# A change to a kernel

A Trainium2 kernel in raw Bass. Each change is traced through the code before it is run; then its result is given, and at the end why.

## The inputs

From the reference program:

~~~python
kernel_name = 'mk_xattn_ffn_d1_seqx_r4_b57ee9'
~~~

The reference program's inputs, by name, type and shape:

~~~text
x: float32 [32, 256, 256]
ctx_1024: float32 [32, 256, 256]
fside_Bx1xSxS2_0: float32 [32, 1, 256, 256]
L0_xattn_Wq: float32 [1024, 256]
L0_xattn_Wk: float32 [1024, 256]
L0_xattn_Wv: float32 [1024, 256]
L0_xattn_Wo: float32 [256, 1024]
L0_ffn_input_ids: int32 [2, 128]
L0_ffn_gate_w: float32 [16, 256]
L0_ffn_gate_b: float32 [16]
L0_ffn_w13: float32 [16, 256, 256]
L0_ffn_w2: float32 [16, 256, 128]
L0_ffn_w13_s: float32 [256, 256]
L0_ffn_w2_s: float32 [256, 128]
~~~

## The kernel

This version passes the check below. Parts that the changes do not touch are left out, as marked.

~~~python
from contextlib import ExitStack
import concourse.bass as bass
from concourse import mybir
F32 = mybir.dt.float32
F32R = mybir.dt.float32r
U32 = mybir.dt.uint32
I32 = mybir.dt.int32
BF16 = mybir.dt.bfloat16
ALU = mybir.AluOpType
ACT = mybir.ActivationFunctionType
AXX = mybir.AxisListType.X
P = 128
EPS = 1e-5
TOPK = 4
ROUTE_SCALE = 2.5
BIG = 3.0e38
DMA = 16
# ... lines 18 to 20 left out
BATCH_TOKENS = 256
# ... lines 22 to 24 left out
GROUP_START = [sum(GROUP_BATCHES[:g]) for g in range(GROUPS + 1)]
EARLY = GROUP_START[-1] - 1
SET_BATCHES = 2
SET_TILES = SET_BATCHES * BATCH_TILES
SETS = GROUP_START[-1] // SET_BATCHES
GROUP_SETS = [n // SET_BATCHES for n in GROUP_BATCHES]
FIRST_SET = [start // SET_BATCHES for start in GROUP_START]
# ... lines 32 to 35 left out
def units_filled(s):
    rows = (s - FIRST_SET[group_of(s)] + 1) * SET_BATCHES * BATCH_TOKENS * TOPK
    return ((rows + N_EXPERTS * (P - 1)) // P + 1) // 2
PAIRS_OF = [units_filled(FIRST_SET[g + 1] - 1) for g in range(GROUPS)]
TABLE_COLUMNS = [-(-2 * pairs // P) for pairs in PAIRS_OF]
# ... lines 41 to 45 left out
class Chain:
    def __init__(self, sem):
        self.sem, self.count = sem, 0
# ... lines 49 to 51 left out
    def here(self, eng):
        if self.count:
            eng.wait_ge(self.sem, self.count)
class Ring:
    def __init__(self, make_tensor, make_sem, name, size, shape, dt):
        self.tiles = [make_tensor(f"{name}{i}", shape, dt) for i in range(size)]
        self.sems = [make_sem(f"s_{name}{i}") for i in range(size)]
        self.size = size
    def tile(self, n):
        return self.tiles[n % self.size]
    def sem(self, n):
        return self.sems[n % self.size]
    def wait(self, eng, n):
        eng.wait_ge(self.sem(n), DMA * (n // self.size + 1))
def f32(ap):
    return ap.bitcast(F32)
def split_products(eng, out, left, right, first=True, last=True):
    eng.matmul(out, left[0], right[0], start=first, stop=False)
    eng.matmul(out, left[0], right[1], start=False, stop=False)
    return eng.matmul(out, left[1], right[0], start=False, stop=last)
class Shared:
    def __init__(self, ctx, nc, B, S, D, n_exp):
        def sb(name, shape, dt=F32):
            return ctx.enter_context(nc.sbuf_tensor(name, shape, dt))
        def sem(name):
            return ctx.enter_context(nc.semaphore(name))
        self.ident = sb("ident", [P, P])
# ... lines 79 to 85 stand in the diff
        self.tri, self.ones = sb("tri", [P, P], BF16), sb("ones", [P, P], BF16)
        self.tile_at = sb("tile_at", [P, max(TABLE_COLUMNS)])
        self.warm = sb("warm", [P, 1])
        self.s_tri, self.s_warm = sem("s_tri"), sem("s_warm")
        self.s_scat = [[sem(f"s_scat{g}_{i}") for i in range(2)] for g in range(GROUPS)]
        self.s_xnout = [sem(f"s_xnout{i}") for i in range(2)]
        self.s_ident, self.s_gate = sem("s_ident"), sem("s_gate")
        wv_at = -(-nc.sbuf_base // 32) * 32
        self.wv = [sb("wv" + part, [P, D // P, ATTENTION_WIDTH], F32R) for part in ("_hi", "_lo")]
        at = -(-nc.sbuf_base // 32) * 32
# ... lines 96 to 98 left out
        self.blocks = [nc.alloc_sbuf_tensor_at(f"block{n}", [P, TOPK * D], F32, offset=at + n * block)[:, :]
                       for n in range(len(self.wqk) * D // P * ATTENTION_WIDTH // (TOPK * D))]
# ... lines 101 to 104 left out
        self.raw += [(block[:, 0:D // P * h1], block[:, D // P * h1:D // P * h1 + D]) for block in self.blocks]
        self.x_third = [nc.alloc_sbuf_tensor_at(f"x_third{n}", [P, D // P, S], F32R, offset=wv_at + 4 * ((2 * n + 1) * ATTENTION_WIDTH + 512))
                        for n in range(2)]
        self.gate_third = nc.alloc_sbuf_tensor_at("gate_third", [P, S // P, EXPERT_WIDTH], F32, offset=wv_at + 4 * (512 + D))
# ... lines 109 to 115 stand in the diff
                            for g in range(GROUPS)]
        self.xn_rows = nc.dram_tensor("xn_rows", [EARLY, S, D], F32, kind="Internal").ap()
        self.router = Router(ctx, nc, self)
# ... lines 119 to 134 left out
    def scattered_here(self, eng, b):
        g = sum(b >= start for start in GROUP_START[1:GROUPS])
        turns = (b - GROUP_START[g]) // 2 + 1
        eng.wait_ge(self.s_scat[g][b % 2], BATCH_TILES * TOPK * DMA * turns)
class Router:
    LEAD = N_EXPERTS // 2
    def __init__(self, ctx, nc, shared):
        def sb(what, shape, dt=F32):
            return ctx.enter_context(nc.sbuf_tensor("r_" + what, shape, dt))
        def sem(what):
            return ctx.enter_context(nc.semaphore("r_" + what))
        self.shared = shared
# ... lines 147 to 161 left out
        self.gap, self.kept = sb("gap", [P, N_EXPERTS]), sb("kept", [P, N_EXPERTS])
# ... lines 163 to 167 left out
        self.s_weight, self.s_ended, self.s_slot = sem("weight"), sem("ended"), sem("slot")
        self.chain = Chain(sem("chain"))
        self.placing = Chain(sem("placing"))
# ... lines 171 to 179 left out
    def choose(self, dve, s, k):
# ... lines 181 to 192 left out
        elif k in (3, 4):
# ... lines 194 to 196 left out
        elif k in (5, 6):
# ... lines 198 to 202 left out
        elif k == 8:
            if s >= 2:
                dve.wait_ge(self.s_slot, s - 1)
# ... lines 206 to 243 left out
    PLACE_STEPS = 23
    def place(self, eng, chain, s, k):
        opens = s in FIRST_SET
        rank, count = self.pos[s % 2][:, 0:SET_TILES, :], self.pos[s % 2][:, SET_TILES, :]
        ends, room, following = self.ends[:, s, :], self.room[:, :], self.following[:, :]
        fresh, gap, kept, within = self.fresh[:, :], self.gap[:, :], self.kept[:, :], self.within[:, :, :]
# ... lines 250 to 300 left out
        elif k in (14, 15, 16):
# ... lines 302 to 319 left out
    def tabulate(self, dve, g):
# ... lines 321 to 323 left out
        count, turn, back = (a[:, :] for a in self.passed)
        dve.wait_ge(self.s_slot, FIRST_SET[g + 1])
        for q in range(TABLE_COLUMNS[g]):
# ... lines 327 to 335 left out
            at = sum(TABLE_COLUMNS[:g]) + q
# ... lines 337 to 341 left out
    shared.attention_operands = operands
def emit_attention(nc, shared, block, ident_dram, gate_wT, gate_b, iota, x, ctxT, mask, wqT, wkT, wvT, woT, x2, w13_sT, w2_sT, w13T, w2T):
    B, S, D = x.shape
# ... lines 345 to 347 left out
    NT = S // P
# ... lines 349 to 361 left out
    router = shared.router
# ... lines 363 to 378 left out
    scatter_at, step = {}, 0
# ... lines 380 to 386 left out
    scattered = 1 + max(b for b, t, j in scatter_at.values())
    reload_at = {step - 8: b for step, (b, t, j) in scatter_at.items() if t + j == 0}
    shared.scattered_before = scattered
# ... lines 390 to 395 left out
    with ExitStack() as ctx:
        def sb(name, shape, dt=F32):
            return ctx.enter_context(nc.sbuf_tensor(name, shape, dt))
        def sem(name):
            return ctx.enter_context(nc.semaphore(name))
# ... lines 401 to 418 left out
        def later_weights(g):
            return range(HALF + 2 * g, HALF + 2 * g + 2) if g < LATER_STEPS else ()
# ... lines 421 to 427 stand in the diff
        assert len(s_x2out) == x_in.size
        xn = shared.rows.tile(2)
# ... lines 430 to 458 left out
        sv = Ring(sb, sem, "sv", 2, [P, NT, D], F32)
# ... lines 460 to 466 left out
        s_bn2, s_agg2, s_veps2, s_rstd2, s_xn2 = (sem(n) for n in ("s_bn2", "s_agg2", "s_veps2", "s_rstd2", "s_xn2"))
# ... lines 468 to 477 left out
        s_pj, s_hi, s_pjfree = sem("s_pj"), sem("s_hi"), sem("s_pjfree")
        s_S, s_T, s_PV = sem("s_S"), sem("s_T"), sem("s_PV")
        s_max, s_exp, s_rinv, s_norm = sem("s_max"), sem("s_exp"), sem("s_rinv"), sem("s_norm")
# ... lines 481 to 483 left out
        uses, number = {}, {}
        def use(step, what):
# ... lines 486 to 528 left out
        assert len(V_STEPS) == 2 * NT == len(WO_STEPS)
        def qk_buf(pair):
            return pair % QK_RING
        def half(a):
            return slice(a * DH, (a + 1) * DH)
        def stacked_here(eng, pair, a):
            eng.wait_ge(s_qkst[pair % 2][a], 2 * DMA * (pair // 2 + 1))
        shared.finished = [(s_pj, len(number)), (shared.s_warm, 1), (router.s_weight, SETS - 1), (s_attlo, G // 2)]
        @block.sync
        def _(sp):
            def load_x(n):
                if n < B:
                    if n >= x_in.size:
                        sp.wait_ge(s_x2out[n % x_in.size], DMA * (n // x_in.size))
                        sp.wait_ge(s_xn2, NT * (min(n - x_in.size, EARLY - 1) + 1))
                    sp.dma_start(x_in.tile(n)[:, :, :], x[n].rearrange("(p t) d -> p t d", p=P)).then_inc(x_in.sem(n), DMA)
            def load_context(n):
                if n < B:
                    if n >= c_in.size:
                        sp.wait_ge(s_clo, n - c_in.size + 1)
                    elif n:
                        sp.wait_ge(s_wlo, ways.index(c_in.tile(n)) + 1)
                    sp.dma_start(c_in.tile(n)[:, :, :], ctxT[n].rearrange("(p k) s -> p k s", p=P)).then_inc(c_in.sem(n), DMA)
            def load_mask(n):
                if n < B:
                    if n >= 2:
                        sp.wait_ge(s_max, H * (n - 1))
                    elif n:
                        sp.wait_ge(s_wlo, ways.index(m_in.tile(n)) + 1)
# ... lines 558 to 566 left out
            def stack(pair):
                src, to = qk_sp[qk_buf(pair)], qk_st[pair % 2]
                sp.wait_ge(s_pjfree, number[("q", pair)] + 1)
# ... lines 570 to 577 left out
            def store(b):
                sp.wait_ge(s_pjfree, number[("wo", b, WO_LAST)] + 1)
                sp.dma_start(x2[b].rearrange("(p t) d -> p t d", p=P), x_in.tile(b)[:, :, :]).then_inc(
# ... lines 581 to 589 left out
            def store_normed(b):
                sp.wait_ge(s_xn2, NT * (b + 1))
                sp.dma_start(shared.xn_rows[b].rearrange("(p t) d -> p t d", p=P), xn2[b % 2][:, :, :]).then_inc(
                    shared.s_xnout[b % 2], DMA)
            def load_normed(b):
                sp.wait_ge(shared.s_xnout[b % 2], DMA * (b // 2 + 1))
                if b >= sv.size:
                    shared.scattered_here(sp, b - sv.size)
                sp.dma_start(sv.tile(b)[:, :, :], shared.xn_rows[b].rearrange("(p t) d -> p t d", p=P)).then_inc(sv.sem(b), DMA)
            load_x(0)
            load_context(0)
            sp.dma_start(ident[:, :], ident_dram).then_inc(shared.s_ident, DMA)
# ... lines 602 to 608 left out
            sp.wait_ge(s_wlo, ways.index(x_in.tile(1)) + 1)
# ... lines 610 to 612 left out
            sp.dma_start(shared.gate[:, :, :], gate_wT.rearrange("(k p) e -> p k e", p=P)).then_inc(shared.s_gate, DMA)
            sp.dma_start(shared.gate_b[:, :], gate_b.partition_broadcast(P)).then_inc(shared.s_gate, DMA)
            sp.dma_start(shared.iota[:, :], iota).then_inc(shared.s_gate, DMA)
            for g in steps:
# ... lines 617 to 627 left out
                if h == XN_OUT_STEP and 0 <= b - 2 < EARLY:
# ... lines 629 to 631 left out
                if g == SHARED_STEP - 6:
                    sp.wait_ge(s_clo, B)
                    for m, source in ((0, w13_sT.rearrange("(k p) n -> p k n", p=P)), (1, w2_sT)):
# ... lines 635 to 641 stand in the diff
                        shared.load_weights(sp, n, w13T, w2T)
                if 0 <= g - WEIGHTS_STEP < 4:
                    sp.wait_ge(s_pj, number[("q", B * NP - 1)] + 1)
# ... lines 645 to 653 left out
        def _(pool):
# ... lines 655 to 667 left out
            pool.wait_ge(router.s_lead, router.LEADS)
            def split_context(b):
                if b >= 2:
                    pool.wait_ge(s_pj, max(number[("k", b * NP - NP - 1)], number[("v", b - 2, 2 * NT - 1)]) + 1)
# ... lines 672 to 691 left out
            def apply_norm2(b, t):
                if t == 0:
                    pool.wait_ge(s_rstd2, b + 1)
                    if b >= 2:
                        pool.wait_ge(shared.s_xnout[b % 2], DMA * (b // 2))
                        pool.wait_ge(s_pj, number[("rT", b - 2)] + 1)
                pool.tensor_scalar(xn2[b % 2][:, t, :], x_in.tile(b)[:, t, :], mv2[:, t, 0:1], rstd2[:, t:t + 1],
                                   ALU.subtract, ALU.mult).then_inc(s_xn2, 1)
            def scatter(b, t, j):
                g = sum(b >= start for start in GROUP_START[1:GROUPS])
                if t + j == 0:
                    if b % SET_BATCHES == 0:
                        pool.wait_ge(router.s_slot, b // SET_BATCHES + 1)
# ... lines 705 to 712 left out
            for g in range(G):
# ... lines 714 to 727 left out
                last.then_inc(s_norm, 1)
# ... lines 729 to 738 left out
                for s, k in place_at.get(g, ()):
                    if k == 0:
                        pool.wait_ge(s_pjfree, number[("rk", s)] + 1)
# ... lines 742 to 747 left out
        def _(pe):
# ... lines 749 to 818 left out
            def scores(g):
# ... lines 820 to 824 left out
                for t in range(NT):
                    at = slice(t * P, (t + 1) * P)
# ... lines 827 to 838 left out
            def values(g):
                pair, a = divmod(g, 2)
                b, j = divmod(pair, NP)
                pe.wait_ge(s_ptlo, g + 1)
                if a == 0 and j % (NP // 2) == 0:
                    pe.wait_ge(s_pjfree, number[("v", b, NT - 1 if j == 0 else 2 * NT - 1)] + 1)
                if g >= 2:
                    pe.wait_ge(s_sum, g - 1)
                for k in range(NT):
                    for part in range(2):
                        last = pe.matmul(pV[g % 2][:, 0:S], V[:, k, j, 2 * a:2 * a + 2, :],
                                         PT[g % PT_RING][part][:, k, :], start=k + part == 0, stop=k == NT - 1 and part == 1)
                last.then_inc(s_PV, 1)
# ... lines 852 to 956 left out
        def _(dve):
# ... lines 958 to 984 left out
            def lo_part(what):
                kind, n = what[0], what[1]
                ps = pj[number[what] % 2]
                if kind == "lg":
                    dve.wait_ge(s_pj, number[what] + 1)
                    turn, at = divmod(n, SET_BATCHES)
# ... lines 991 to 1033 left out
                last.then_inc(s_pjfree, 1)
            def inverse_sums(g):
                r = g % E_RING
                dve.wait_ge(s_exp, g + 1)
                if g >= E_RING:
                    dve.wait_ge(s_norm, g - E_RING + 1)
# ... lines 1040 to 1050 left out
            for g in steps:
                b, h = divmod(g, H)
                if 0 <= g < G:
                    r = g % E_RING
                    dve.wait_ge(s_S, g + 1)
                    if g < E_RING:
                        dve.wait_ge(s_wlo, ways.index(E[g]) + 1)
                    if h == 0:
                        m_in.wait(dve, b)
                    if g >= E_RING:
                        dve.wait_ge(s_T, g - E_RING + 1)
# ... lines 1062 to 1107 left out
                if g == SHARED_STEP + 1:
                    dve.wait_ge(shared.s_swhi, 1)
                    for at, source in ((slice(0, 2 * EXPERT_WIDTH), c_in.tiles[0]), (slice(2 * EXPERT_WIDTH, None), shared.gate)):
                        dve.tensor_tensor(shared.sw13[1][:, :, at], source[:, :, :], f32(shared.sw13[0][:, :, at]), ALU.subtract)
                    dve.tensor_tensor(shared.sw2[1], c_in.tiles[1][:, 0, :], f32(shared.sw2[0]), ALU.subtract).then_inc(shared.s_swlo, 1)
# ... lines 1113 to 1123 left out
def emit_experts(nc, shared, block, x2, w13T, w2T, out):
    B, S, D = x2.shape
    N_EXP = w13T.shape[0]
    INTER = w2T.shape[1]
    NT, NK = S // P, D // P
    H1 = 2 * INTER
# ... lines 1130 to 1141 stand in the diff
            units.append(("sorted", g, k))
            while len(waiting) > ENDING and first_c[g] + k + 1 >= sorted_before(waiting[0] // SET_BATCHES) + 4 * (waiting[0] % SET_BATCHES) + 2:
                units.append(("dense", waiting.pop(0)))
    units += [("dense", b) for b in waiting]
    units.insert(LATE_AT, ("dense", LAST))
    assert count_of("dense", units) == B
    U = len(units)
    at_dense = {u[1]: i for i, u in enumerate(units) if u[0] == "dense"}
    at_sorted = {first_c[u[1]] + u[2]: i for i, u in enumerate(units) if u[0] == "sorted"}
# ... lines 1151 to 1167 stand in the diff
            scatter_at.setdefault(at + n * BATCH_STEPS // (NT * TOPK), []).append((b, n // TOPK, n % TOPK))
        at += BATCH_STEPS
    COMBINE = 4
    TILE_STEPS, LAST_STEPS, LANDED = 2.0, 1.2, 7
# ... lines 1172 to 1179 stand in the diff
        from_step = start + take
    gather_at = {}
    for n, step in enumerate(gather_of):
        gather_at.setdefault(step, []).append(n)
    PARK, SUM = "park", "sum"
    uses = []
    for b in range(B):
        i, first, last = at_dense[b], gather_of[b * NT], gather_of[b * NT + 1]
        if b in PARKED:
            uses.append((i + 3, i + 6, PARK, b))
            uses.append((first + 1, last + COMBINE + 2, SUM, b))
        else:
            uses.append((min(i + 3, first + 1), max(i + 6, last + COMBINE + 2), SUM, b))
    uses.sort()
    use_of = {u[2:]: n for n, u in enumerate(uses)}
    joins = {b: b not in PARKED for b in range(B)}
    loads_at, stores_at = {}, {}
    for n, (load, store, kind, b) in enumerate(uses):
# ... lines 1198 to 1212 stand in the diff
    def is_last(i):
        return is_a("dense", i) and units[i][1] == LAST
    def works(i):
        return 0 <= i < U and units[i][0] != "none"
    def worked(i):
        return sum(u[0] != "none" for u in units[:max(i, 0)])
    def sorted_number(i):
        return first_c[units[i][1]] + units[i][2]
# ... lines 1221 to 1224 left out
    with ExitStack() as ctx:
        def sb(name, shape, dt=F32):
            return ctx.enter_context(nc.sbuf_tensor(name, shape, dt))
        def sem(name):
            return ctx.enter_context(nc.semaphore(name))
        def pair_of(name, shape):
            return sb(name + "_hi", shape, F32R), sb(name + "_lo", shape, F32R)
        sorted_rows = shared.sorted_rows
        expert_rows = [nc.dram_tensor(f"expert_rows{g}", [2 * PAIRS_OF[g] * P, D], F32, kind="Internal").ap()
                       for g in range(GROUPS)]
        w13 = pair_of("w13", [P, N_EXP, NK, H1])
# ... lines 1236 to 1258 stand in the diff
        xT = [pair_of(f"exT{n}", [P, NK, S]) for n in range(2)] + [shared.x_third]
        gate_act = [sb(f"gate_act{n}", [P, NT, INTER]) for n in range(2)] + [shared.gate_third]
        NXT, NGA = len(xT), len(gate_act)
        hT = [pair_of(f"ehT{n}", [P, NT, P]) for n in range(2)] + [shared.hidden_third]
        NHT = len(hT)
        NYS = 3
        YS_BLOCK = 4
# ... lines 1266 to 1276 stand in the diff
        expert_of = sb("expert_of", [1, 2 * first_c[-1]], I32)
        pT = [ctx.enter_context(nc.psum_tensor(f"epT{n}", [P, NK, S], F32)) for n in range(2)]
        pG = [ctx.enter_context(nc.psum_tensor(f"epG{n}", [P, NT, H1], F32)) for n in range(2)]
# ... lines 1280 to 1284 left out
        s_norm = sem("e_norm")
        VARIANCE, INVERSE, SHIFT, NORMED = 1, 2, 3, 4
        s_T, s_xhi, s_xlo = sem("e_T"), sem("e_xhi"), sem("e_xlo")
# ... lines 1288 to 1290 left out
        s_rank, s_placed = sem("e_rank"), sem("e_placed")
# ... lines 1292 to 1299 left out
        def activated_free(eng, i):
# ... lines 1301 to 1303 left out
            elif earlier:
                eng.wait_ge(s_hlo, worked(earlier[-1]) + 1)
            elif worked(i) == NGA - 1:
                eng.wait_ge(s_w2lo, 1)
        def hidden_here(eng, i):
            if is_sorted(i):
                eng.wait_ge(s_hT, turned(i) + 1)
            else:
                eng.wait_ge(s_hid, worked(i) + 1)
# ... lines 1313 to 1316 left out
        def gate_part(i):
            return pG[worked(i) % 2][:, :, 0:INTER] if is_sorted(i) else pG[worked(i) % 2][:, 0, :].rearrange("p (t q) -> p t q", t=NT)
        def up_part(i):
            return pG[worked(i) % 2][:, :, INTER:H1] if is_sorted(i) else pG[worked(i) % 2][:, 1, :].rearrange("p (t q) -> p t q", t=NT)
        def split13(e, part):
            return w13[part][:, e, :, :]
        def split2(e, part):
            return w2[part][:, e, :]
# ... lines 1325 to 1331 stand in the diff
            for n in range(2):
                shared.scattered_here(eng, scattered - 1 - n)
                shared.cleared_here(eng, SETS - 1 - n)
        @block.sync
        def _(sp):
            def load_weights(e, held):
                sp.wait_ge(s_w13lo, held + 1)
                sp.wait_ge(s_w2lo, held + 1)
                shared.load_weights(sp, e, w13T, w2T)
# ... lines 1341 to 1365 stand in the diff
            def store_acc(use):
                kind, b = uses[use][2:]
# ... lines 1368 to 1371 left out
                sp.dma_start(rows_of(out[b] if kind == SUM else x2[b]), acc[acc_of[use]][:, :, :]).then_inc(s_accout[acc_of[use]], DMA)
            def load_sorted(i):
                g, k = units[i][1:]
                c = sorted_number(i)
                if k == 0:
# ... lines 1377 to 1384 stand in the diff
            def store_sorted(i):
                g, k = units[i][1:]
# ... lines 1387 to 1389 left out
                sp.dma_start(rows_of(expert_rows[g][(k - 1) * S:(k + 1) * S, :]), ys[q % NYS][:, :, :]).then_inc(s_yst[q % NYS], DMA)
            def load_to_scatter(b):
# ... lines 1392 to 1397 stand in the diff
                sp.wait_ge(router.s_ended, g + 1)
                for q in range(TABLE_COLUMNS[g]):
                    n, at = min(P, 2 * PAIRS_OF[g] - q * P), 2 * first_c[g] + q * P
                    column = sum(TABLE_COLUMNS[:g]) + q
# ... lines 1402 to 1408 stand in the diff
                    spread_experts(0)
                for e, held in again_at.get(i, ()):
                    load_weights(e, held)
                if i == TABLE_AT + 1:
                    spread_experts(1)
                if is_a("sorted", i + 6) and sorted_number(i + 6) % 2 == 0:
                    load_sorted(i + 6)
                if is_a("sorted", i - 5) and sorted_number(i - 5) % 2:
                    store_sorted(i - 5)
                for b in fetch_at.get(i, ()):
                    load_to_scatter(b)
                for use in stores_at.get(i, ()):
                    store_acc(use)
# ... lines 1422 to 1428 stand in the diff
            pool.memset(mhalf[:, :], -0.5).then_inc(s_const, 1)
            pool.wait_ge(s_const, 1)
            def inverse_std():
                pool.wait_ge(s_norm, VARIANCE)
                pool.tensor_tensor(rstd[:, :], veps[:, :], mhalf[:, :], ALU.pow).then_inc(s_norm, 1)
# ... lines 1434 to 1438 left out
            def keep_pace(i):
                if worked(i - 4):
                    pool.wait_ge(s_y, worked(i - 4))
            def scatter(b, t, j):
                g = sum(b >= start for start in GROUP_START[1:GROUPS])
                n = b - scattered
                if t + j == 0:
                    if b % SET_BATCHES == 0:
                        pool.wait_ge(router.s_slot, b // SET_BATCHES + 1)
                        shared.cleared_here(pool, b // SET_BATCHES)
                    if b == LAST:
                        pool.wait_ge(s_norm, NORMED)
                    else:
                        pool.wait_ge(s_toscat[n % 2], DMA * (n // 2 + 1))
                rows = xn_last if b == LAST else to_scatter[n % 2]
                pool.indirect_dma_start(
                    out=sorted_rows[g], out_offset=bass.IndirectOffsetOnAxis(ap=shared.slot[:, b * NT + t, j:j + 1], axis=0),
                    in_=rows[:, t, :], in_offset=None).then_inc(shared.s_scat[g][b % 2], DMA)
            def gather(n, j):
                s = n // SET_TILES
                g = group_of(s)
                if j == 0:
                    if n % SET_TILES == 0:
                        for r in range(NYS):
                            stored = [q for q in range(sorted_before(s) // 2) if q % NYS == r]
                            pool.wait_ge(s_yst[r], DMA * len(stored))
                    if n == 0:
                        pool.wait_ge(s_w13lo, N_EXP)
                        pool.wait_ge(s_w2lo, N_EXP)
                    if n >= NCB:
                        pool.wait_ge(s_cadd, n - NCB + 1)
                pool.indirect_dma_start(
# ... lines 1471 to 1480 stand in the diff
                    scatter(b, t, j)
                for n, j in gathers_at.get(i, ()):
                    gather(n, j)
        @block.tensor
        def _(pe):
            def transposed(i):
                u = units[i]
                if is_last(i):
                    pe.wait_ge(s_norm, NORMED)
                    rows = xn_last
                elif u[0] == "dense":
                    m = before_last.index(u[1])
                    pe.wait_ge(s_xln[m % NLN], DMA * (m // NLN + 1))
                    rows = x_ln[m % NLN]
                else:
                    c = sorted_number(i)
                    q = c // 2
                    pe.wait_ge(s_xg[q % NXG], DMA * (q // NXG + 1))
                    rows = xg[q % NXG][:, quad_tiles(c), :]
                w = worked(i)
                if w >= 2:
                    pe.wait_ge(s_xlo, w - 1)
                for t in range(NT):
                    for k in range(NK):
                        last = pe.transpose(pT[w % 2][:, k, t * P:(t + 1) * P], rows[:, t, k * P:(k + 1) * P], shared.ident[:, :])
                last.then_inc(s_T, 1)
            experts = {}
            def gate_up(i):
                u, w = units[i], worked(i)
# ... lines 1510 to 1512 left out
                if u[0] == "dense":
                    if i == 0:
                        pe.wait_ge(shared.s_swlo, 1)
# ... lines 1516 to 1519 left out
                    if is_last(i):
                        pe.wait_ge(s_placed, 1)
# ... lines 1522 to 1526 left out
                else:
# ... lines 1528 to 1532 left out
                    if k2 % 2 == 0:
                        _, values = nc.values_load_multi_w_load_instructions(
# ... lines 1535 to 1544 left out
            def hidden_T(i):
# ... lines 1546 to 1548 left out
                if earlier:
                    pe.wait_ge(s_hlo, worked(earlier[-1]) + 1)
                elif hidden_at(i) is pR:
                    pe.wait_ge(s_placed, 2)
# ... lines 1553 to 1574 left out
            for i in STEPS:
# ... lines 1576 to 1583 left out
                for s, at in LATE_RANKS.items():
                    if i == at:
                        router.ranks(pe, s, pR).then_inc(s_rank, 1)
        @block.scalar
        def _(act):
            ATTENTION_INPUT_FROM = 6
            def weight_hi(e):
                shared.weights_here(act, e)
                if e == ATTENTION_INPUT_FROM:
                    for n in range(4):
                        act.wait_ge(shared.s_rows_out[n], DMA * (B // 4))
                a = shared.raw_weights(e)[0]
                act.activation(split13(e, 0), a, ACT.Copy).then_inc(s_whi, 1)
            def x_hi(i):
                w = worked(i)
                act.wait_ge(s_T, w + 1)
# ... lines 1600 to 1609 left out
            def keep_logits(i):
                w = worked(i)
                act.wait_ge(s_GU, w + 1)
                act.activation(router.sc[SET % 2][:, NT:2 * NT, :], pR[:, 0:NT * N_EXP].rearrange("p (t e) -> p t e", t=NT), ACT.Copy).then_inc(s_lg, 1)
# ... lines 1614 to 1655 left out
        def _(dve):
# ... lines 1657 to 1664 left out
            def statistics():
                dve.wait_ge(s_xlast, DMA)
# ... lines 1667 to 1672 left out
                dve.tensor_scalar(veps[:, :], mv[:, :, 1], EPS, None, ALU.add).then_inc(s_norm, 1)
            def shift():
                dve.wait_ge(s_norm, INVERSE)
                dve.scalar_tensor_tensor(nmr[:, :], mv[:, :, 0], -1.0, rstd[:, :], ALU.mult, ALU.mult).then_inc(s_norm, 1)
# ... lines 1677 to 1693 left out
            def add_shared(i):
                b = units[i][1]
                use = dense_use(b)
# ... lines 1697 to 1701 left out
            def combine(n, part):
                b, t = divmod(n, NT)
                use = use_of[SUM, b]
# ... lines 1705 to 1713 left out
                dve.wait_ge(s_cg[n % NCB], TOPK * DMA * (n // NCB + 1))
                if joins[b] and at_dense[b] + 5 <= gather_of[n] + COMBINE:
                    dve.wait_ge(s_yde, turn_of[b] + 1)
                if t == 0:
                    acc_here(dve, use)
                    dve.wait_ge(router.s_weight, b // SET_BATCHES + 1)
# ... lines 1720 to 1727 left out
            for i in STEPS:
# ... lines 1729 to 1739 left out
                for n in gather_at.get(i - COMBINE, ()):
                    combine(n, 0)
                for e in weights_at.get(i, ()):
                    weight_lo(e)
                if works(i):
# ... lines 1745 to 1751 stand in the diff
                        router.choose(dve, SET, k)
                for turn, (s, at) in enumerate(LATE_RANKS.items()):
                    if i == at:
# ... lines 1755 to 1762 stand in the diff
                    router.tabulate(dve, 1)
                for n in gather_at.get(i - COMBINE, ()):
                    combine(n, 1)
def program(nc, ins, out):
    B, S, D = ins["x"].shape
    n_exp = ins["gate_wT"].shape[1]
    x2 = nc.dram_tensor("x_plus_attention", [B, S, D], F32, kind="Internal").ap()
    comb = nc.dram_tensor("combination_weights", [B, n_exp, S], F32, kind="Internal").ap()
    with ExitStack() as ctx:
        shared = Shared(ctx, nc, B, S, D, n_exp)
# ... lines 1773 to 1775 left out
def kernel(**inputs):
# ... lines 1777 to 1794 left out
    ins = {n: nc.dram_tensor(f"in_{n}", a.shape, mybir.dt.from_np(a.dtype), kind="ExternalInput").ap()
# ... lines 1796 to 1800 left out
~~~

## The check

Each version is built for the chip and then run in the instruction-level simulator with its race detector on. The run must end, and the outputs must be finite and agree with the reference within bounds. A version can fail by a data race, a semaphore race, a deadlock, NaN or inf, wrong values, a read of memory that it has not written, or a refusal by the build. The simulator fills memory that was never written with NaN and refuses most reads of bytes that still belong to an earlier tile.

## Change 1, to the kernel above

~~~diff
--- before.py
+++ after.py
@@ -79,7 +79,7 @@
         self.gate = sb("gate", [P, D // P, n_exp])
         self.gate_b = sb("gate_b", [P, n_exp])
         self.iota = sb("iota", [P, n_exp])
-        self.rows = Ring(sb, sem, "rows", 3, [P, S // P, D], F32)
+        self.rows = Ring(sb, sem, "rows", 5, [P, S // P, D], F32)
         self.slot = sb("slot", [P, B * S // P, TOPK], U32)
         self.weight = sb("weight", [P, B * S // P, TOPK])
         self.ended = sb("ended", [P, sum(TABLE_COLUMNS)], I32)
@@ -109,7 +109,8 @@
         self.sw13 = [w[:, :, 0:2 * EXPERT_WIDTH + n_exp] for w in self.wv]
         self.hidden_third = [w[:, :, 288:288 + P] for w in self.wv]
         self.sw2 = [w[:, 0, 512:512 + D] for w in self.wv]
-        self.s_first_rows, self.s_sw, self.s_swhi, self.s_swlo = (sem(n) for n in ("s_first_rows", "s_sw", "s_swhi", "s_swlo"))
+        self.s_sw, self.s_swhi, self.s_swlo = (sem(n) for n in ("s_sw", "s_swhi", "s_swlo"))
+        self.s_first_rows = [sem(f"s_first_rows{n}") for n in range(3)]
         self.s_rows_out = [sem(f"s_rows_out{i}") for i in range(4)]
         self.s_zero = [sem(f"s_zero{n}") for n in range(2)]
         self.sorted_rows = [nc.dram_tensor(f"sorted_rows{g}", [2 * PAIRS_OF[g] * P, D], F32, kind="Internal").ap()
@@ -421,7 +422,9 @@
         def wo_weight(g):
             return W_V + g - WO_FROM if 0 <= g - WO_FROM < W_O - W_V else None
         ident = shared.ident
-        x_in = Ring(sb, sem, "x_in", 4, [P, NT, D], F32)
+        def x_tile(name, shape, dt):
+            return {"x_in0": shared.rows.tile(3), "x_in1": shared.rows.tile(4)}.get(name) or sb(name, shape, dt)
+        x_in = Ring(x_tile, sem, "x_in", 4, [P, NT, D], F32)
         c_in = Ring(sb, sem, "c_in", 2, [P, NK, S], F32)
         m_in = Ring(sb, sem, "m_in", 2, [P, NT, S], F32)
         s_x2out = shared.s_rows_out
@@ -635,7 +638,13 @@
                         to = c_in.tiles[m][:, 0, :] if m else c_in.tiles[m][:, :, :]
                         sp.dma_start(to, source).then_inc(shared.s_sw, DMA)
                     sp.wait_ge(s_pj, number[("xT", B - 1)] + 1)
-                    sp.dma_start(xn[:, :, :], shared.xn_rows[0].rearrange("(p t) d -> p t d", p=P)).then_inc(shared.s_first_rows, DMA)
+                    sp.dma_start(xn[:, :, :], shared.xn_rows[0].rearrange("(p t) d -> p t d", p=P)).then_inc(shared.s_first_rows[0], DMA)
+                    for n in range(2):
+                        kept = B - x_in.size + n
+                        sp.wait_ge(s_x2out[n], DMA * (kept // x_in.size + 1))
+                        sp.wait_ge(s_xn2, NT * (kept + 1))
+                        sp.dma_start(x_in.tile(n)[:, :, :], shared.xn_rows[n + 1].rearrange("(p t) d -> p t d", p=P)).then_inc(
+                            shared.s_first_rows[n + 1], DMA)
                 if g == WEIGHTS_STEP - 4:
                     sp.wait_ge(s_pj, number[("v", B - 1, 2 * NT - 1)] + 1)
                     for n in range(2):
@@ -1130,12 +1139,12 @@
     LAST = B - 1
     router = shared.router
     assert B == GROUP_START[-1] and N_EXP == N_EXPERTS and S == BATCH_TOKENS and EARLY == LAST
-    PARKED, LATE_AT = [0, 1, 2, LAST], 5
+    PARKED, LATE_AT = [0, 1, 2, LAST], 8
     units = [("dense", b) for b in PARKED if b != LAST]
     first_c = [sum(PAIRS_OF[:g]) for g in range(GROUPS + 1)]
     def sorted_before(s):
         return first_c[group_of(s)] + units_filled(s)
-    ENDING = 5
+    ENDING = 10
     waiting = [b for b in range(B) if b not in PARKED]
     for g in range(GROUPS):
         for k in range(PAIRS_OF[g]):
@@ -1151,17 +1160,19 @@
     in_turn = [u[1] for u in units if u[0] == "dense"]
     turn_of = {b: m for m, b in enumerate(in_turn)}
     before_last = [b for b in in_turn if b != LAST]
-    CHOOSE_AT = LATE_AT + 1
+    SPLIT_STEPS = 12
+    CHOOSE_AT = SPLIT_STEPS - 1
     LATE_RANKS = {SETS - 2: 0, SETS - 1: CHOOSE_AT + 9}
-    LATE_PLACES = 4
+    LATE_PLACES, POOL_PLACES = 3, 2
     LATE_STEPS = -(-router.PLACE_STEPS // LATE_PLACES)
+    POOL_STEPS = -(-router.PLACE_STEPS // POOL_PLACES)
     TABLE_AT = LATE_RANKS[SETS - 1] + LATE_STEPS + 1
     scattered = shared.scattered_before
     BATCH_STEPS, SCATTER_FROM = 4, 10
     scatter_at, fetch_at, at = {}, {}, SCATTER_FROM
     for b in range(scattered, B):
         if b // SET_BATCHES in LATE_RANKS:
-            at = max(at, LATE_RANKS[b // SET_BATCHES] + LATE_STEPS + 2)
+            at = max(at, LATE_RANKS[b // SET_BATCHES] + (LATE_STEPS if b // SET_BATCHES == SETS - 1 else POOL_STEPS) + 2)
         if b != LAST:
             fetch_at.setdefault(at - 3, []).append(b)
         for n in range(NT * TOPK):
@@ -1172,8 +1183,8 @@
     gather_of, gathers_at, from_step = [], {}, float(at)
     for n in range(B * NT):
         s = n // SET_TILES
-        take = LAST_STEPS if s == SETS - 1 else TILE_STEPS
         start = max(from_step, at_sorted[sorted_before(s) - 1] + LANDED)
+        take = LAST_STEPS if start >= U else TILE_STEPS
         gather_of.append(int(start))
         for j in range(TOPK):
             gathers_at.setdefault(int(start + j * take / TOPK), []).append((n, j))
@@ -1198,15 +1209,16 @@
         loads_at.setdefault(load, []).append(n)
         stores_at.setdefault(store, []).append(n)
     assert all(pairs % 2 == 0 for pairs in PAIRS_OF)
-    NACC = 7
+    NACC, LATER, IN_BLOCKS = 12, 3, 4
+    LATER_FROM = max(scatter_at) + 3
     STEPS = range(-6, max(stores_at) + 1)
     weights_at = {}
     for e in range(N_EXP):
-        weights_at.setdefault(e * 10 // N_EXP - 1, []).append(e)
+        weights_at.setdefault(e * SPLIT_STEPS // N_EXP - 1, []).append(e)
     again_at = {}
     for e in range(len(shared.raw), N_EXP):
         held = shared.raw_slot(e)
-        again_at.setdefault(held * 10 // N_EXP, []).append((e, held))
+        again_at.setdefault(held * SPLIT_STEPS // N_EXP, []).append((e, held))
     SET = SETS - 1
     def is_a(kind, i):
         return 0 <= i < U and units[i][0] == kind
@@ -1236,23 +1248,25 @@
         w2 = pair_of("w2", [P, N_EXP, D])
         assert H1 == 2 * EXPERT_WIDTH
         sw13, sw2 = shared.sw13, shared.sw2
-        x_ln = [shared.rows.tile(2), sb("x_ln3", [P, NT, D])] + [shared.rows.tile(n) for n in range(2)]
+        x_ln = [shared.rows.tile(n) for n in (2, 3, 4, 0)]
         NLN = len(x_ln)
-        s_xln = [shared.s_first_rows] + [sem(f"e_xln{n}") for n in range(1, NLN)]
+        READY = len(shared.s_first_rows)
+        s_xln = shared.s_first_rows + [sem(f"e_xln{n}") for n in range(READY, NLN)]
         xn_last = sb("xn_last", [P, NT, D])
         s_xlast = sem("e_xlast")
         s_toscat = [sem(f"e_toscat{n}") for n in range(2)]
         acc_of, acc_turn = [], []
-        free_at = {n: n - NACC - 100 if n >= 2 else -100 for n in range(NACC)}
+        free_at = {n: LATER_FROM if n >= NACC - LATER else SPLIT_STEPS + 1 if n < IN_BLOCKS else n - NACC - 100 for n in range(NACC)}
         for load, store, kind, b in uses:
             n = min((n for n in range(NACC) if free_at[n] <= load), key=lambda n: free_at[n])
             acc_turn.append(acc_of.count(n))
             acc_of.append(n)
             free_at[n] = store
         blocks = shared.blocks
-        acc = [blocks[7][:, n * NT * D:(n + 1) * NT * D].rearrange("p (t d) -> p t d", d=D) for n in range(2)]
-        acc += [sb(f"acc{n}", [P, NT, D]) for n in range(2, NACC)]
-        s_accin, s_accout = [sem(f"e_accin{n}") for n in range(NACC)], [sem(f"e_accout{n}") for n in range(NACC)]
+        acc = [blocks[7 - n // 2 * 4][:, n % 2 * NT * D:(n % 2 + 1) * NT * D].rearrange("p (t d) -> p t d", d=D) for n in range(IN_BLOCKS)]
+        KEPT_ROWS = NACC - LATER - 1
+        acc += [sb(f"acc{n}", [P, NT, D]) for n in range(IN_BLOCKS, KEPT_ROWS)] + [shared.rows.tile(1)]
+        s_accin, s_accout = [sem(f"e_accin{n}") for n in range(NACC - LATER)], [sem(f"e_accout{n}") for n in range(NACC - LATER)]
         NXG = 3
         xg = [sb(f"xg{n}", [P, QUAD_TILES, D]) for n in range(NXG)]
         s_xg = [sem(f"e_xg{n}") for n in range(NXG)]
@@ -1266,11 +1280,17 @@
         raw_in = {n: max(e for e in range(N_EXP) if shared.raw_slot(e) == len(shared.wv) + n) for n in range(len(blocks))}
         ys = [blocks[YS_BLOCK + n].rearrange("p (t d) -> p t d", d=D) for n in range(NYS)]
         s_yst = [sem(f"e_yst{n}") for n in range(NYS)]
-        NCB = 4
+        NCB = 3
         cbuf = [blocks[n].rearrange("p (j d) -> p j d", d=D) for n in range(NCB)]
         s_cg = [sem(f"e_cg{n}") for n in range(NCB)]
-        x_last = xg[NXG - 1][:, 0:NT, :]
         to_scatter = [sb(f"to_scatter{n}", [P, NT, D]) for n in range(2)]
+        x_last = to_scatter[1]
+        acc += [xn_last] + to_scatter
+        s_accin += [s_xlast] + s_toscat
+        s_accout += shared.s_rows_out[0:LATER]
+        loaded_before = [0] * (NACC - LATER) + [DMA] + [DMA * len(range(scattered + n, LAST, 2)) for n in range(2)]
+        stored_before = [0] * (NACC - LATER) + [DMA * B // len(shared.s_rows_out)] * LATER
+        assert len(acc) == NACC and LATER_FROM > LATE_AT
         st6, mv = sb("est", [P, NT, 6]), sb("emv", [P, NT, 2])
         veps, rstd, nmr = (sb(f"e{what}", [P, NT]) for what in ("veps", "rstd", "nmr"))
         mhalf = sb("emhalf", [P, NT])
@@ -1325,7 +1345,8 @@
         def dense_use(b):
             return use_of[PARK if b in PARKED else SUM, b]
         def acc_here(eng, use):
-            eng.wait_ge(s_accin[acc_of[use]], DMA * (acc_turn[use] + 1))
+            n = acc_of[use]
+            eng.wait_ge(s_accin[n], loaded_before[n] + DMA * (acc_turn[use] + 1))
         def attention_done(eng):
             for what, count in shared.finished:
                 eng.wait_ge(what, count)
@@ -1341,25 +1362,32 @@
             def load_last():
                 sp.wait_ge(shared.s_rows_out[LAST % 4], DMA * (LAST // 4 + 1))
                 sp.dma_start(x_last[:, :, :], rows_of(x2[LAST])).then_inc(s_xlast, DMA)
+            def xn_stored(b):
+                sp.wait_ge(shared.s_xnout[b % 2], DMA * (b // 2 + 1))
             def load_dense(b):
                 m = before_last.index(b)
                 if m >= NLN:
                     sp.wait_ge(s_T, worked(at_dense[before_last[m - NLN]]) + 1)
-                if m in (2, 3):
-                    kept = EARLY - 1 - (EARLY - 1 - m) % 2
-                    sp.wait_ge(shared.s_xnout[m % 2], DMA * (kept // 2 + 1))
+                if m == READY:
+                    xn_stored(EARLY - 1 - (EARLY - 1) % 2)
                 sp.wait_ge(shared.s_xnout[b % 2], DMA * (b // 2 + 1))
                 sp.dma_start(x_ln[m % NLN][:, :, :], rows_of(shared.xn_rows[b])).then_inc(s_xln[m % NLN], DMA)
             def load_acc(use):
                 kind, b = uses[use][2:]
-                if acc_of[use] < 2 and acc_turn[use] == 0:
+                if acc_of[use] < IN_BLOCKS and acc_turn[use] == 0:
                     sp.wait_ge(s_w13lo, N_EXP)
                     sp.wait_ge(s_w2lo, N_EXP)
+                if acc_of[use] >= NACC - LATER and acc_turn[use] == 0:
+                    for b2 in (LAST - 1, LAST):
+                        shared.scattered_here(sp, b2)
+                    sp.wait_ge(s_T, worked(at_dense[LAST]) + 1)
+                if acc_of[use] == KEPT_ROWS and acc_turn[use] == 0:
+                    xn_stored(EARLY - 1 - EARLY % 2)
                 if acc_turn[use]:
-                    sp.wait_ge(s_accout[acc_of[use]], DMA * acc_turn[use])
+                    sp.wait_ge(s_accout[acc_of[use]], stored_before[acc_of[use]] + DMA * acc_turn[use])
                 summed = use_of.get((PARK, b)) if kind == SUM else None
                 if summed is not None:
-                    sp.wait_ge(s_accout[acc_of[summed]], DMA * (acc_turn[summed] + 1))
+                    sp.wait_ge(s_accout[acc_of[summed]], stored_before[acc_of[summed]] + DMA * (acc_turn[summed] + 1))
                 else:
                     sp.wait_ge(shared.s_rows_out[b % 4], DMA * (b // 4 + 1))
                 sp.dma_start(acc[acc_of[use]][:, :, :], rows_of(x2[b])).then_inc(s_accin[acc_of[use]], DMA)
@@ -1377,8 +1405,6 @@
                     for b in (GROUP_START[g + 1] - 2, GROUP_START[g + 1] - 1):
                         shared.scattered_here(sp, b)
                 q = c // 2
-                if q == NXG - 1:
-                    sp.wait_ge(s_norm, NORMED)
                 if q >= NXG:
                     sp.wait_ge(s_T, worked(at_sorted[2 * (q - NXG) + 1]) + 1)
                 sp.dma_start(xg[q % NXG][:, :, :], rows_of(sorted_rows[g][k * S:(k + 2) * S, :])).then_inc(s_xg[q % NXG], DMA)
@@ -1392,6 +1418,8 @@
                 n = b - scattered
                 if n >= 2:
                     shared.scattered_here(sp, b - 2)
+                elif n == 1:
+                    sp.wait_ge(s_norm, NORMED)
                 sp.wait_ge(shared.s_xnout[b % 2], DMA * (b // 2 + 1))
                 sp.dma_start(to_scatter[n % 2][:, :, :], rows_of(shared.xn_rows[b])).then_inc(s_toscat[n % 2], DMA)
             def spread_experts(g):
@@ -1402,7 +1430,7 @@
                     sp.dma_start(expert_of[0:1, at:at + n], shared.ended[0:n, column:column + 1]).then_inc(s_et[g], DMA)
             attention_done(sp)
             for i in STEPS:
-                if is_a("dense", i + 5) and not is_last(i + 5) and i + 5:
+                if is_a("dense", i + 5) and not is_last(i + 5) and before_last.index(units[i + 5][1]) >= READY:
                     load_dense(units[i + 5][1])
                 if i == -2:
                     load_last()
@@ -1422,7 +1450,7 @@
                 for use in loads_at.get(i, ()):
                     load_acc(use)
             for n in range(NACC):
-                sp.wait_ge(s_accout[n], DMA * acc_of.count(n))
+                sp.wait_ge(s_accout[n], stored_before[n] + DMA * acc_of.count(n))
         @block.gpsimd
         def _(pool):
             attention_done(pool)
@@ -1471,10 +1499,16 @@
                     out=cbuf[n % NCB][:, j, :], out_offset=None, in_=expert_rows[g][0:units_filled(s) * S, :],
                     in_offset=bass.IndirectOffsetOnAxis(ap=shared.slot[:, n, j:j + 1], axis=0)).then_inc(s_cg[n % NCB], DMA)
             for i in STEPS:
-                if i == LATE_AT - 4:
+                if i == LATE_AT - 6:
                     inverse_std()
                 for e in weights_at.get(i, ()):
                     split_second(e)
+                at = i - LATE_RANKS[SETS - 2] - 1
+                if 0 <= at < POOL_STEPS:
+                    if at == 0:
+                        pool.wait_ge(s_placed, 1)
+                    for k in range(POOL_PLACES * at, min(POOL_PLACES * (at + 1), router.PLACE_STEPS)):
+                        router.place(pool, router.placing, SETS - 2, k)
                 if i in scatter_at or i in gathers_at:
                     keep_pace(i)
                 for b, t, j in scatter_at.get(i, ()):
@@ -1745,7 +1779,7 @@
                     hidden(i)
                 if works(i - 2):
                     hidden_lo(i - 2)
-                if is_last(i + 5):
+                if is_last(i + 7):
                     statistics()
                 if 0 <= i - CHOOSE_AT < (router.SET_STEPS + 1) // 2:
                     for k in range(2 * (i - CHOOSE_AT), min(2 * (i - CHOOSE_AT) + 2, router.SET_STEPS)):
@@ -1755,8 +1789,9 @@
                         dve.wait_ge(s_rank, turn + 1)
                         router.keep_ranks(dve, s, pR).then_inc(s_placed, 1)
                         dve.wait_ge(s_placed, turn + 1)
-                        dve.wait_ge(router.s_slot, s)
-                    if 0 < i - at <= LATE_STEPS:
+                        if s == SETS - 1:
+                            dve.wait_ge(router.s_slot, s)
+                    if s == SETS - 1 and 0 < i - at <= LATE_STEPS:
                         for k in range(LATE_PLACES * (i - at - 1), min(LATE_PLACES * (i - at), router.PLACE_STEPS)):
                             router.place(dve, router.chain, s, k)
                 if i == TABLE_AT:
~~~

### Trace

**Step 1, the hunks.**
1. `shared.rows` grows from 3 to 5 tiles.
2. `s_first_rows` becomes a list of three semaphores.
3. `x_in0` and `x_in1` become rows tiles 3 and 4.
4. Three batches of normed rows are preloaded in the attention.
5. `LATE_AT` goes 5 to 8 and `ENDING` 5 to 10.
6. `SPLIT_STEPS` = 12, `CHOOSE_AT` = 11, and the places split into `LATE_PLACES` = 3 and `POOL_PLACES` = 2.
7. `take` follows `start >= U`.
8. `NACC` = 12, with four accumulators in blocks and three `LATER`.
9. `x_ln` is tiles 2, 3, 4, 0. `acc` gains rows tile 1, `xn_last` and `to_scatter`.
10. `NCB` = 3, and `x_last` is `to_scatter[1]`.
11. The loads change their waits.
12. The pool places set SETS-2. `statistics` moves to LAST-7, `inverse_std` to `LATE_AT - 6`.

**Step 2, space.** Two tiles enter `Shared` and two leave the attention: net 0. In the experts part rows gain two; `x_ln3` goes, and the separate `acc` tiles fall from five (2..6) to four (4..7). Net 0 again. Semaphores: +2 in rows, +2 first_rows, -2 xln, +4 accin/accout, -1 cg. Five more against the 256 on the core, of which some are reserved; the full total is not printed.

**Step 3, names and lengths.** `Ring` calls `make_tensor("x_in0", ...)`, so the dictionary hits with the same shape. `acc` has 4 + 4 + 1 + 1 + 2 = 12 entries, and `KEPT_ROWS` = 8 is rows tile 1. `s_accin` is 9 + 3, `s_accout` 9 + 3. Lengths agree with `NACC`.

**Step 4, the preload.** Are tiles 3 and 4 free when `xn_rows[1]` and `[2]` arrive? `kept` = B-4+n. `stored_before` uses DMA*B//4, so B must be a multiple of 4, and then `kept % 4` = n. The waits are `s_x2out[n]` at its last count for that slot (store landed) and `s_xn2 >= NT*(kept+1)` (pool read finished, itself behind the statistics). B-3 is below EARLY = B-1, so that count is reached.

Do the DRAM rows exist? `load_normed` on this same queue waits on `s_xnout` for each batch; the lines that fill `scatter_at`, from which `reload_at` is made, are left out, but the early batches belong long before the last ones. Could the wait need a `store` issued later on sp? `store(B-3)` must precede SHARED_STEP-6. Neither position is printed. The neighbouring waits require the last context and `xT` of B-1, so this is late, but the distance stays open.

**Step 5, x_ln order.** LAST sits at unit 8, so `before_last` starts 0, 1, 2 and matches the preload. `s_xln[0..2]` get 16 each. m = 3 goes to tile 0 behind `xn_stored(EARLY-1-(EARLY-1)%2)`; EARLY is odd, so that is the last even batch. m = 4 waits `s_T` and expects 32. Rows tile 1 waits for EARLY-1-EARLY%2 = EARLY-2, the last odd batch. PE reads of both are behind `attention_done`.

**Step 6, x_last in to_scatter[1].** It is loaded at step -2. `load_to_scatter` for n = 1 waits `NORMED`; `xg` loses the matching wait because it no longer holds x_last. Statistics run at step 1, the inverse at 2, and the fetch of n = 1 comes no earlier than step 11. The step of `shift` is left out; it must precede the transposes of unit 8. No circle shows.

**Step 7, pool placing.** Step 0: PE ranks, DVE `keep_ranks`, `s_placed` = 1. Steps 1..12: pool waits `s_placed` 1 and does 2 places a step, 12*2 >= 23. It used `router.placing` in attention, so its chain count continues, and the semaphore waits between dependent Pool instructions come with it. Is the scratch shared with DVE's place of SETS-1? DVE at step 20 keeps `wait_ge(router.s_slot, s)` = SETS-1, reached only after the pool's set. The removed wait for SETS-2 guarded pool against DVE; both are now pool, behind its chain. `choose` for SETS-1 waits `s_slot` at s-1 at k = 8, as it did beside pool placing in the attention. PSUM stays with DVE's `keep_ranks`.

**Step 8, schedule.** SETS-2 scatters no earlier than 0+12+2 = 14. `LATE_STEPS` = 8, so places run at 21..28, table at 29, SETS-1 scatters from 30 to 37. Would the first unit of group 1 come too early? The group sizes are hidden; `x` has 32 batches, but a smaller trial with 16 batches, 16 experts and groups of 8 gives 40 pairs, and that unit near 46. sp reaches its load at 40, while pool step 37 needs only `s_y` of `worked(33)`. No cycle there.

**Step 9, accumulators.** Under the same sizes, U = 96 and dense 5..14 stand at 86..95. Their uses load at 59, 63, 67, ... 95 and store from 92 on. At 91 nine are live, and LATER_FROM is 40, so `min` over slots is not empty. Early parks use slots 4..7 (free at -108 and after).

Blocks: 7 and 3 for `acc`, 4..6 for `ys`, 0..2 for `cbuf`. Disjoint. The `acc` blocks open at 13; the last split is at step 10, and sp waits both counts at N_EXP. `ys` waits through `raw_in`, whose slots are hidden: slower splits could delay it, and an ACT writer ahead of its own `weight_hi` would hang. Ten raw slots and 16 experts reuse six; those are blocks 0..3, 6 and 7, which leaves 4 and 5 with early experts and 6 with expert 14.

**Step 10, LATER accumulators.** First use waits scatters of LAST-1 and LAST; their two parity counts cover LAST-2 as well, hence both `to_scatter` tiles and `xn_last`. PE's read is covered by `s_T` of LAST. `s_toscat` base counts range(scattered+n, LAST, 2), exactly its earlier loads. `s_rows_out` base is 16*B/4. Could a store's increment meet an older wait? Stores there follow gathers that waited for all splits, and expert 6's `weight_hi` waited for all of `s_rows_out`. Ordered.

**Step 11, NCB = 3.** `gather(n)` waits combine n-3. At two steps per tile that combine is two steps earlier. At 1.2 it may be in the same or next DVE step, but only after U, where DVE needs no later gather. It stalls, then proceeds. A batch's `acc` load at first+1 precedes its combine at first+4.

**Step 12, weighing.** Every reuse has a closing wait. The riskiest access is the preload into `x_in.tile(n)`, closed by `sp.wait_ge(s_x2out[n], DMA * (kept // x_in.size + 1))` and the `s_xn2` wait. The leftover risk is a hang, from that wait on sp's own store or from hidden step positions such as `hidden_at` on pR and the split waits of sorted units. No fault is shown, so a pass is forecast.

Verdict before the run: it passes the check (chance of passing: 71 in 100).

### Result

The version failed with a data race.

~~~text
PsumBankConflict: PSUM bank conflict (core 0): PE WRITE(epT1) and the earlier DVE READ(pj1) both use PSUM bank 1, partitions 0-31, and nothing orders them: the earlier instruction is DVE instruction #5151 and engine PE is only synchronized with DVE instructions through #5150.
Prior Instruction I-40924 : DVE TensorTensor wait:S[s_pjfree]>=887 out=[dt.float32@x_in3_set+256:[[512, 128], [1, 256]]] in=[dt.float32@pj1_set:[[512, 128], [1, 256]], dt.float32@x_in3_set+256:[[512, 128], [1, 256]]] op=AluOpType.add  update:S[s_pjfree]++1
Current Instruction I-42917 :  PE Matmult wait:S[s_first_rows1]>=16 out=[dt.float32@epT1_set:[[512, 128], [1, 128]]] in=[dt.float32@ident_set:[[128, 128], [1, 128]], dt.float32@rows3_set:[[512, 128], [1, 128]]] start_tensor_calc=True stop_tensor_calc=True is_transpose=True tile_size=(128, 128) tile_position=(0, 0) 
~~~

## Trying a fix

The message sets PE's transpose into `epT1`, waiting only for `s_first_rows1` at 16, against DVE #5151, the addition from `pj1` into `x_in3` that raises `s_pjfree` after a wait at 887; PE knows DVE through #5150. Both use bank 1. `shared.finished` holds `s_pj`, which counts products made, and no `s_pjfree`, which counts reads of `pj` ended. Before the change unit 1's rows came from `load_dense`, issued by `sp` after `attention_done(sp)` and likely after its last `store`, which waits for `s_pjfree`. The three-semaphore preload sends unit 1, and unit 2, without that. The repair must order PE's first writes after the last `pj` read. Putting the count in `shared.finished` and waiting for it before the first transpose covers all three preloaded units and every engine that calls `attention_done`.

~~~diff
--- before.py
+++ after.py
@@ -537,5 +537,5 @@
         def stacked_here(eng, pair, a):
             eng.wait_ge(s_qkst[pair % 2][a], 2 * DMA * (pair // 2 + 1))
-        shared.finished = [(s_pj, len(number)), (shared.s_warm, 1), (router.s_weight, SETS - 1), (s_attlo, G // 2)]
+        shared.finished = [(s_pj, len(number)), (s_pjfree, len(number)), (shared.s_warm, 1), (router.s_weight, SETS - 1), (s_attlo, G // 2)]
         @block.sync
         def _(sp):
@@ -1519,4 +1519,6 @@
         def _(pe):
             def transposed(i):
+                if worked(i) == 0:
+                    attention_done(pe)
                 u = units[i]
                 if is_last(i):
~~~

Unit 0's transpose now waits for the full `s_pjfree` count, and the `epT1` write follows it on PE, so DVE #5151 is ordered. No space or semaphore is added. The count assumes one increment for each entry of `number`, as `lo_part` and the printed waits suggest; a missing last increment would hang. The other waits already hold `sp` and `pool`, so they are reachable in the attention. A later fault in the large schedule change may have been hidden, which is the larger risk. Chance of passing: 77 in 100.

The patched version stopped with an error in the simulator.

~~~text
RuntimeError: Attempt to update semaphore #200 e_chain but uncleared and last updated by s_chi
~~~

### A second try, on top of the first

The run shows the bank conflict gone and a second fault that it hid. Semaphore #200, `e_chain` of the experts part, is updated while it still carries the value from `s_chi`, likely a semaphore of the attention released with its `ExitStack`. Likely the experts part first receives unused numbers, and ran out of them. The change adds two semaphores in `rows`, two in `s_first_rows`, and in the experts part four for `s_accin` and `s_accout`, less two in `s_xln` and one in `s_cg`: five more. The repair must give back at least five. On one accumulator load and store strictly alternate: the store follows DVE's wait for the load, and the next load waits for the store. One semaphore can count both, at 32 a turn, which frees nine.

~~~diff
--- before.py
+++ after.py
@@ -1267,5 +1267,7 @@
         KEPT_ROWS = NACC - LATER - 1
         acc += [sb(f"acc{n}", [P, NT, D]) for n in range(IN_BLOCKS, KEPT_ROWS)] + [shared.rows.tile(1)]
-        s_accin, s_accout = [sem(f"e_accin{n}") for n in range(NACC - LATER)], [sem(f"e_accout{n}") for n in range(NACC - LATER)]
+        s_accin = [sem(f"e_acc{n}") for n in range(NACC - LATER)]
+        s_accout = list(s_accin)
+        acc_step = [2 * DMA] * (NACC - LATER) + [DMA] * LATER
         NXG = 3
         xg = [sb(f"xg{n}", [P, QUAD_TILES, D]) for n in range(NXG)]
@@ -1347,5 +1349,5 @@
         def acc_here(eng, use):
             n = acc_of[use]
-            eng.wait_ge(s_accin[n], loaded_before[n] + DMA * (acc_turn[use] + 1))
+            eng.wait_ge(s_accin[n], loaded_before[n] + acc_step[n] * acc_turn[use] + DMA)
         def attention_done(eng):
             for what, count in shared.finished:
@@ -1385,8 +1387,8 @@
                     xn_stored(EARLY - 1 - EARLY % 2)
                 if acc_turn[use]:
-                    sp.wait_ge(s_accout[acc_of[use]], stored_before[acc_of[use]] + DMA * acc_turn[use])
+                    sp.wait_ge(s_accout[acc_of[use]], stored_before[acc_of[use]] + acc_step[acc_of[use]] * acc_turn[use])
                 summed = use_of.get((PARK, b)) if kind == SUM else None
                 if summed is not None:
-                    sp.wait_ge(s_accout[acc_of[summed]], stored_before[acc_of[summed]] + DMA * (acc_turn[summed] + 1))
+                    sp.wait_ge(s_accout[acc_of[summed]], stored_before[acc_of[summed]] + acc_step[acc_of[summed]] * (acc_turn[summed] + 1))
                 else:
                     sp.wait_ge(shared.s_rows_out[b % 4], DMA * (b // 4 + 1))
@@ -1451,5 +1453,5 @@
                     load_acc(use)
             for n in range(NACC):
-                sp.wait_ge(s_accout[n], stored_before[n] + DMA * acc_of.count(n))
+                sp.wait_ge(s_accout[n], stored_before[n] + acc_step[n] * acc_of.count(n))
         @block.gpsimd
         def _(pool):
~~~

Nine fewer semaphores against five more leaves the total four below the version that passed, so no number of the attention should be handed out again. Each load reaches 32 times the turn plus 16 and each store the next multiple of 32; the three `LATER` accumulators keep their separate counts. A left-out wait on `s_accin` or `s_accout` would break this. That the numbers ran out is inferred, and a further fault may stand behind this one. Chance of passing: 66 in 100.

The patched version passed the check.

The run confirms both patches together; the chip was not tried, and neither the second patch nor `s_pjfree` in `shared.finished` was tested alone. The full `s_pjfree` count in `shared.finished` adds more order than unit 1 needs. The shared accumulator counts add no wait. "The repair must give back at least five" is unproven: the total is not printed. The reuse of released numbers was a guess at left-out lines.

## Why change 1 failed

The rule for the first fault: two engines may use one PSUM bank and quadrant only in an order that a semaphore carries. For `w` = 1 `transposed` has no `s_xlo` wait, so its printed wait is for the rows alone. Before the change that was enough, because `store` does `sp.wait_ge(s_pjfree, number[("wo", b, WO_LAST)] + 1)` on the queue that later issued `load_dense(1)`.

The PSUM page of the Trainium skill says a TensorE write and a VectorE read on one bank and quadrant raise `PSUM_COLLISION` and spoil data when they overlap. A chip is exposed too; whether they overlap in time is not run.

The rule for the second fault comes from its message: a semaphore number that still carries a value from updates under one name may not be updated under another without a clear between. The version passed once nine semaphores were given back, which fits a total that had grown too large for separate numbers; the allocator is not printed.

The trace in hindsight. Step 5 went wrong. It checked that tiles 2, 3, 4 matched the preload and that `s_xln[0..2]` get 16, and stopped at the SBUF bytes. It never asked what else the removed `load_dense(1)` had ordered. Its "PE reads of both are behind `attention_done`" speaks of SBUF bytes only; no count in that call covered DVE's last read of `pj1`.

Enough was printed to raise the question: `if w >= 2: pe.wait_ge(s_xlo, w - 1)` leaves units 0 and 1 with only the row wait, and the preload sits in the attention's step loop. The allocation of `pj` is not printed, but `pj` is used in the attention and `pT` is allocated in the later experts context, so shared banks had to be suspected.

Step 7 treated PSUM only for the ranks, and Step 12's "Every reuse has a closing wait" was false for PSUM. The hang that Step 4 left open did not occur. Step 2 counted five more semaphores rightly, but weighed them only against 256 and did not carry the unprinted total into Step 12's leftover risk.

To carry over. When a load is moved ahead of a phase change, list every order its semaphore carried from earlier waits on the issuing queue, and check that some chain of waits, through any engine, puts the first write to each reused PSUM bank after the last read of it. When a change adds semaphores and their total is not known, keep that as an open risk.
